# A change to a kernel

A Trainium2 kernel in raw Bass. Each change is traced through the code before it is run; then its result is given, and at the end why.

## The inputs

From the reference program:

~~~python
kernel_name = 'mk_seq_preln_d1_jaxref_r8_e7e0e7'
~~~

The reference program's inputs, by name, type and shape:

~~~text
L0_attn_x: float32 [8, 512, 128]
L0_attn_Wq: float32 [128, 1024]
L0_attn_bq: float32 [1024]
L0_attn_Wkv: float32 [128, 2048]
L0_attn_bkv: float32 [2048]
L0_attn_Wo: float32 [1024, 128]
L0_attn_bo: float32 [128]
L0_ffn_w1s: float32 [128, 512]
L0_ffn_w2s: float32 [128, 512]
L0_ffn_w3s: float32 [512, 128]
L0_ffn_W1: float32 [8, 128, 512]
L0_ffn_W2: float32 [8, 128, 512]
L0_ffn_W3: float32 [8, 512, 128]
L0_ffn_Wg: float32 [128, 8]
~~~

## The kernel

This version passes the check below. Parts that the changes do not touch are left out, as marked.

~~~python
from contextlib import ExitStack
import concourse.bass as bass
from concourse import mybir
F32 = mybir.dt.float32
F32R = mybir.dt.float32r
BF16 = mybir.dt.bfloat16
F16 = mybir.dt.float16
U32 = mybir.dt.uint32
I32 = mybir.dt.int32
ALU = mybir.AluOpType
ACT = mybir.ActivationFunctionType
AX_X = mybir.AxisListType.X
P = 128
BATCH, SEQ, EMB = 8, 512, 128
HEADS, DHEAD = 16, 64
HALF = DHEAD // 2
GROUP = P // HALF
GROUPS = HEADS // GROUP
QT = SEQ // P
UNITS = [[(0, 0), (1, 0), (1, 1)], [(2, k) for k in range(3)], [(3, k) for k in range(4)]]
NU = len(UNITS)
STEPS = GROUP * NU
BSTEPS = GROUPS * STEPS
GW = GROUP * DHEAD
TILES = BATCH * QT
EPS = 1e-5
EXPERTS, INTER = 8, 512
TOKENS = BATCH * SEQ
ROW = EMB + 1
NOBODY = TOKENS
RTILES = TILES + EXPERTS - 1
SLOTS = RTILES * P
CHUNK = INTER // P
RING = 8
AHEAD = 2
# ... lines 36 to 41 stand in the diff
def chunks_of(hg, last=False):
    kinds = [OT0, OT1, WO]
    kinds += [] if last and hg == GROUPS - 1 else [QB, V01, V23]
    kinds += [] if last and hg >= GROUPS - 2 else [KA, KB, QA]
    kinds += {1: [BACK, LN2] if last else [BACK, LN2, LNT], 2: [LG]}.get(hg, [])
    return sorted(kinds, key=lambda k: (SLOT_OF[k], -k))
def chunks_before(hg, kind, last=False):
    return sum(len(chunks_of(i, last)) for i in range(hg)) + chunks_of(hg, last).index(kind)
CHUNKS_PER_BATCH = sum(len(chunks_of(i)) for i in range(GROUPS))
assert CHUNKS_PER_BATCH % 2 == 0
def chunk_at(b, hg, kind, last=False):
# ... lines 53 to 59 left out
def attention(nc, ctx, x, wqk, wv, wo, bqk, bv, bo, tables, x_res, xn2, logits, xt2_all, zeros_to, consts):
    def sb(name, shape, dt):
        return ctx.enter_context(nc.sbuf_tensor(name, shape, dt))
    def sem(name):
        return ctx.enter_context(nc.semaphore(name))
    NG = GROUPS
    wqk_hi = sb("wqk_hi", [P, NG, 4, P], F16)
    wqk_lo = sb("wqk_lo", [P, NG, 4, P], F16)
    wv_hi = sb("wv_hi", [P, NG, GW], F16)
    wv_lo = sb("wv_lo", [P, NG, GW], F16)
    wo_hi = sb("wo_hi", [P, 2 * NG, EMB], F16)
    wo_lo = sb("wo_lo", [P, 2 * NG, EMB], F16)
    wo_raw = xn2[:, :, :].rearrange("p t r -> p (t r)")[:, 0:2 * NG * EMB].rearrange("p (g m) -> p g m", m=EMB)
    rope = sb("rope", [P, 2, 2, 2, SEQ], F32)
    bqk_s = sb("bqk_s", [P, NG, 4], F32)
# ... lines 75 to 82 stand in the diff
    stats = sb("stats", [P, QT, 6], F32)
    mv = sb("mv", [P, QT, 2], F32)
    veps = sb("veps", [P, QT], F32)
    mhalf = sb("mhalf", [P, QT], F32)
    wait_pad = sb("wait_pad", [P, 1], F32)
    rstd = sb("rstd", [P, QT], F32)
    xn = sb("xn", [P, QT, EMB], F32)
# ... lines 90 to 92 left out
    rstd2 = sb("rstd2", [P, QT], F32)
    xn2_t = sb("xn2_t", [P, QT, EMB], F32)
    xt2 = sb("xt2", [P, SEQ], F32)
    wg_s = sb("wg_s", [P, EXPERTS], F32)
    xt_hi = sb("xt_hi", [P, 2, SEQ], F16)
    xt_lo = sb("xt_lo", [P, 2, SEQ], F16)
    k_half = sb("k_half", [P, 2, SEQ], F32)
# ... lines 100 to 115 stand in the diff
    w_down, wo_down = (down[:, i:i + 1].bitcast(F32) for i in range(2))
    w_pieces = ((wqk_hi, wqk_lo, 0, 1), (wv_hi, wv_lo, 0, 1), (wqk_hi, wqk_lo, 1, 2), (wqk_hi, wqk_lo, 2, NG), (wv_hi, wv_lo, 1, NG))
    def w_piece(k):
        hi, lo, g0, g1 = w_pieces[k]
        first, wide = (0, 4 * P) if hi is wqk_hi else (NG * 4 * P, GW)
# ... lines 121 to 126 stand in the diff
    negmax = sb("negmax", [P, 2, QT, GROUP], F32)
    rowsum = sb("rowsum", [P, 2, QT, GROUP], F32)
    recip = sb("recip", [P, QT, GROUP], F32)
    o_sb = sb("o_sb", [P, QT, GW], F32)
    ot_hi = sb("ot_hi", [P, 2, QT, P], F16)
    ot_lo = sb("ot_lo", [P, 2, QT, P], F16)
    with ExitStack() as pctx:
        ps_s = pctx.enter_context(nc.psum_tensor("ps_s", [P, 2, 512], F32))
        ps_pt = pctx.enter_context(nc.psum_tensor("ps_pt", [P, 2, 512], F32))
        ps_o = pctx.enter_context(nc.psum_tensor("ps_o", [P, 2, 2, GW], F32))
        ps_m = pctx.enter_context(nc.psum_tensor("ps_m", [P, 2, 512], F32))
        in_qkv = sem("in_qkv")
        in_rope = sem("in_rope")
        in_w = sem("in_w")
# ... lines 141 to 146 left out
        wsplit = sem("wsplit")
# ... lines 148 to 166 left out
        rhi = sem("rhi")
        rlo = sem("rlo")
        stacked = [sem(f"stacked{h}") for h in range(GROUP)]
        wsum = sem("wsum")
        wnorm = sem("wnorm")
        scaling = sem("scaling")
        scaled = sem("scaled")
        wosum = sem("wosum")
# ... lines 175 to 181 stand in the diff
        maxed = sem("maxed")
        expd = sem("expd")
        turned = sem("turned")
        pthi = sem("pthi")
        ptlo = sem("ptlo")
        pvd = sem("pvd")
# ... lines 188 to 197 left out
        def tiles_of(u):
            blocks = UNITS[u]
            return [(i, slice(P * min(n for n, b in enumerate(blocks) if b[0] == i),
                              P * (1 + max(n for n, b in enumerate(blocks) if b[0] == i))))
                    for i in sorted({b[0] for b in blocks})]
        def place(j):
            return j % NU, (j % STEPS) // NU, (j // STEPS) % 2
        @block.sync
        def _(sp):
            xr = x.rearrange("b (t p) e -> p (b t) e", p=P)
            sp.dma_start(x_res[:, QT:2 * QT, :], xr[:, 0:QT, :]).then_inc(in_x0, 16)
            sp.dma_start(w_raw[:, 0:4 * NG * P], wqk).then_inc(in_qkv, 16)
            sp.dma_start(w_raw[:, 4 * NG * P:4 * NG * P + NG * GW], wv).then_inc(in_qkv, 16)
            sp.dma_start(ident[:, :], tables["ident"]).then_inc(in_qkv, 16)
# ... lines 212 to 218 stand in the diff
            for name in next_consts:
                sp.dma_start(consts[name][:, :], tables[name]).then_inc(in_next, 16)
            sp.dma_start(x_res[:, 2 * QT:, :], xr[:, QT:, :]).then_inc(in_x, 16)
            def stack_head(G, h):
                used = STEPS * (G - 1) + NU * (h + 1)
                if not isinstance(G, int):
                    used = sp.snap(used)
                if h == 0:
                    sp.wait_ge(rlo, 2 * G + 2)
# ... lines 228 to 237 stand in the diff
            def save_xn2(b):
                dst = xn2[:, bass.ds(b * QT, QT), 0:EMB] if isinstance(b, int) else xn2_slot(b)
                x_off = b * (P * SEQ) if isinstance(b, int) else sp.snap(b * (P * SEQ))
                sp.wait_ge(ln2, 13 * b + 13)
                sp.dma_start(dst, xn2_t[:, :, :]).then_inc(xn2_saved, 16)
                x_dst = bass.AP(tensor=xt2_all.tensor, offset=x_off, ap=[[SEQ, P], [1, SEQ]])
# ... lines 244 to 248 left out
            def batch(b, last):
                for hg in range(NG - 1 if last else NG):
                    for h in range(GROUP):
# ... lines 252 to 256 left out
            for h in range(GROUP):
# ... lines 258 to 267 left out
        def _(pool):
            nc.gpsimd.memset(mhalf[:, :], -0.5).then_inc(const, 1)
            nc.gpsimd.memset(ones_f[:, :], 1.0).then_inc(const, 1)
# ... lines 271 to 277 left out
            def rstd_of(b):
                if 0 < b:
                    pool.wait_ge(ln, 13 * b + 8)
                    nc.gpsimd.tensor_scalar(veps[:, :], mv[:, :, 1], EPS, X_UP ** -2, ALU.add, ALU.mult).then_inc(ln, 1)
                pool.wait_ge(ln, 13 * b + 9)
                nc.gpsimd.tensor_tensor(rstd[:, :], veps[:, :], mhalf[:, :], ALU.pow).then_inc(ln_rstd, 1)
            def rstd2_of(b):
                if b < BATCH:
                    pool.wait_ge(ln2, 13 * b + 8)
                    nc.gpsimd.tensor_scalar(veps2[:, :], mv2[:, :, 1], EPS, 1.0, ALU.add, ALU.mult).then_inc(ln2, 1)
                pool.wait_ge(ln2, 13 * b + 9)
                nc.gpsimd.tensor_tensor(rstd2[:, :], veps2[:, :], mhalf[:, :], ALU.pow).then_inc(ln2_rstd, 1)
            def normalised(out, slot, mv, rstd, ln, ln_rstd, n):
# ... lines 291 to 295 left out
                nc.gpsimd.tensor_tensor(out[:, :, :], out[:, :, :], by_row(rstd[:, :]), ALU.mult).then_inc(ln, 2)
# ... lines 297 to 305 left out
            def k_products(G):
                for ab in range(2):
                    pool.wait_ge(kbd, 2 * G + ab + 1)
                    nc.gpsimd.tensor_tensor(prod[:, 0, ab, :, :], k_half[:, ab:ab + 1, :].broadcast_to([P, 2, SEQ]),
                                            rope[:, 0, ab, :, :], ALU.mult).then_inc(kmul, 1)
            def q_first(G):
                pool.wait_ge(qad, G - 1)
                pool.wait_ge(radd, 2 * G)
                nc.gpsimd.tensor_tensor(prod[:, 1, 0, :, :], qa_half[:, :].unsqueeze(1).broadcast_to([P, 2, SEQ]),
                                        rope[:, 1, 0, :, :], ALU.mult).then_inc(qam, 1)
            def rotate(G, kq):
                if kq:
                    pool.wait_ge(qam, G)
                pool.wait_ge(qmul if kq else kmul, G + 3 if kq else 2 * G + 2)
                pool.wait_ge(rlo, 2 * (G - 1) + kq + 1)
                nc.gpsimd.tensor_tensor(rot[:, kq, :, :], prod[:, kq, 0, :, :], prod[:, kq, 1, :, :],
# ... lines 322 to 340 stand in the diff
                high(G, 1)
                q_low(G)
                if norm is not None:
                    norm_rows(norm)
                if next_k:
                    q_first(G + 1)
# ... lines 347 to 350 left out
                    rotate(G + 1, 0)
                    high(G + 1, 0)
                    k_low(G + 1)
            def batch(b, last):
                for hg in range(NG):
                    if not (last and hg == NG - 1):
# ... lines 357 to 363 stand in the diff
            high(1, 0)
            k_low(1)
            for b in range(BATCH):
                batch(b, b == BATCH - 1)
            rstd2_of(BATCH)
        @block.scalar
        def _(act):
# ... lines 371 to 377 stand in the diff
            def xt_high(b, at):
                m, bank = at
                act.wait_ge(chunk, m + 1)
                nc.scalar.copy(xt_hi[:, b % 2, :], ps_m[:, bank, :]).then_inc(xt_h, 1)
            def xt2_copy(b, at):
                m, bank = at
                act.wait_ge(chunk, m + 1)
                act.wait_ge(xt2_saved, 16 * b + 16)
                nc.scalar.copy(xt2[:, :], ps_m[:, bank, :]).then_inc(xt2d, 1)
            def high(G, kq):
                act.wait_ge(radd, 2 * G + kq + 1)
                nc.scalar.copy(halves[G % 2][:, :, kq, :], rot[:, kq, :, :]).then_inc(rhi, 1)
            def k_bias(G, ab, hg, at, first):
                m, bank = at
                act.wait_ge(chunk, m + 1)
                if not first:
                    act.wait_ge(kmul, 2 * (G - 1) + ab + 1)
                nc.scalar.activation(k_half[:, ab, :], ps_m[:, bank, :], ACT.Identity, bias=bqk_s[:, hg, ab:ab + 1]).then_inc(kbd, 1)
            def q_bias(G, hg, at):
# ... lines 397 to 399 left out
                nc.scalar.activation(qa_half[:, :], ps_m[:, bank, :], ACT.Identity, bias=bqk_s[:, hg, QA:QA + 1]).then_inc(qad, 1)
            def v_first(G, c, par, at, first):
                m, bank = at
                act.wait_ge(chunk, m + 1)
                if not first:
                    act.wait_ge(pvd, STEPS * (G - 1) + 3)
                nc.scalar.activation(v_parts[:, par, 0, 2 * c:2 * c + 2, :].rearrange("p t d -> p (t d)"), ps_m[:, bank, :],
                                     ACT.Copy, scale=V_DOWN).then_inc(v1, 1)
            def exp(n, j):
                u, h, par = place(j)
# ... lines 410 to 416 stand in the diff
                u = j % NU
                act.wait_ge(turned, n + 4)
                act.wait_ge(pvd, n + 1)
                nc.scalar.copy(pt_hi[u][:, :, :].rearrange("p k q -> p (k q)"),
                               ps_pt[:, j % 2, 0:len(UNITS[u]) * P]).then_inc(pthi, 1)
            def ot_copy(c, at):
                m, bank = at
                act.wait_ge(chunk, m + 1)
                nc.scalar.copy(ot_hi[:, :, 2 * c:2 * c + 2, :].rearrange("p f t q -> p f (t q)"),
                               ps_m[:, bank, :].rearrange("p (f q) -> p f q", f=2)).then_inc(otd, 1)
# ... lines 427 to 447 left out
                                k_bias(G + 1, kind, (hg + 2) % NG, chunk_at(b, hg, kind, last), False)
                        if hg == 1 and t == SLOT_OF[LN2]:
                            xt2_copy(b, chunk_at(b, hg, LN2, last))
                        if hg == 1 and not last and t == SLOT_OF[LNT]:
                            xt_high(b + 1, chunk_at(b, hg, LNT, last))
            xt_high(0, first_chunk(0))
# ... lines 454 to 468 stand in the diff
            for ab in range(2):
                k_bias(1, ab, 1, first_chunk(8 + ab), False)
            high(0, 1)
            for k in range(3, len(w_pieces)):
                w_high(k)
            act.wait_ge(woscaled, 1)
            nc.scalar.activation(wo_hi[:, :, :], wo_raw, ACT.Copy, scale=wo_up).then_inc(woh, 1)
# ... lines 476 to 484 left out
        def _(dve):
# ... lines 486 to 499 left out
            def ln_veps(n, mv, veps, ln, shrink):
                dve.wait_ge(ln, 13 * n + 8)
                nc.vector.tensor_scalar(veps[:, :], mv[:, :, 1], EPS, shrink, ALU.add, ALU.mult).then_inc(ln, 1)
            def ln_apply(slot, n, out, mv, rstd, ln, ln_rstd):
                dve.wait_ge(ln_rstd, n + 1)
                xs = x_res[:, bass.ds(slot * QT, QT), :]
                for t in range(QT):
                    nc.vector.tensor_scalar(out[:, t, :], xs[:, t, :], mv[:, t, 0:1], rstd[:, t:t + 1],
                                            ALU.subtract, ALU.mult).then_inc(ln, 1)
            def take_logits(b, at):
                m, bank = at
                dve.wait_ge(chunk, m + 1)
                nc.vector.tensor_copy(logits[:, bass.ds(b * QT, QT), :].rearrange("p t e -> p (t e)"),
                                      ps_m[:, bank, 0:QT * EXPERTS]).then_inc(lgd, 1)
            def xt_low(b, bank):
                dve.wait_ge(xt_h, b + 1)
                nc.vector.tensor_tensor(xt_lo[:, b % 2, :], ps_m[:, bank, :], xt_hi[:, b % 2, :], ALU.subtract).then_inc(xt_l, 1)
            def q_products(G, ab, hg, at, first):
                m, bank = at
                dve.wait_ge(chunk, m + 1)
                if not first:
                    dve.wait_ge(radd, 2 * G)
                nc.vector.scalar_tensor_tensor(
# ... lines 523 to 535 stand in the diff
                    if i:
                        dve.wait_ge(ready, min(i, 4))
                    kinds = {} if then is None else {"op1": then}
                    nc.vector.tensor_scalar(out, src, x, y, op, **kinds).then_inc(ready, 1)
                dve.wait_ge(ready, 6)
                nc.vector.tensor_scalar(down[:, k:k + 1], n[4], 23, None, ALU.logical_shift_left).then_inc(ready, 1)
                nc.vector.tensor_scalar(up[:, k:k + 1], n[5], 23, None, ALU.logical_shift_left).then_inc(ready, 1)
                dve.wait_ge(ready, 8)
            def w_low(k):
                hi, lo, raw = w_piece(k)
                dve.wait_ge(wsplit_hi, k + 1)
                nc.vector.scalar_tensor_tensor(out=lo, in0=raw, scalar=w_up, in1=hi, op0=ALU.mult, op1=ALU.subtract).then_inc(wsplit, 1)
            def v_low(G, c, par, bank):
                dve.wait_ge(v1, 2 * G + c + 1)
                vp = v_parts[:, par, :, 2 * c:2 * c + 2, :].rearrange("p k t d -> p k (t d)")
                nc.vector.scalar_tensor_tensor(out=vp[:, 1, :], in0=ps_m[:, bank, :], scalar=V_DOWN, in1=vp[:, 0, :],
                                               op0=ALU.mult, op1=ALU.subtract).then_inc(v2, 1)
# ... lines 553 to 560 stand in the diff
                dve.wait_ge(pthi, n + 1)
                nc.vector.tensor_tensor(pt_lo[u][:, :, :].rearrange("p k q -> p (k q)"), ps_pt[:, j % 2, 0:len(UNITS[u]) * P],
                                        pt_hi[u][:, :, :].rearrange("p k q -> p (k q)"), ALU.subtract).then_inc(ptlo, 1)
            def reciprocals(g, par):
                dve.wait_ge(expd, STEPS * g + STEPS + 3)
                nc.vector.reciprocal(recip[:, :, :], rowsum[:, par, :, :]).then_inc(rec, 1)
                dve.wait_ge(rec, g + 1)
            def normalise(g, c):
                dve.wait_ge(pvd, STEPS * g + (STEPS - NU + 1 if c == 0 else STEPS) + 3)
                nc.vector.tensor_tensor(
                    o_sb[:, 2 * c:2 * c + 2, :].rearrange("p t (h d) -> p (t h) d", d=DHEAD),
                    ps_o[:, c, :, :].rearrange("p t (h d) -> p (t h) d", d=DHEAD),
                    recip[:, 2 * c:2 * c + 2, :].rearrange("p t h -> p (t h)").unsqueeze(2).broadcast_to([P, 2 * GROUP, DHEAD]),
                    ALU.mult).then_inc(normed, 1)
            def ot_low(G, c, at):
# ... lines 576 to 578 left out
                nc.vector.tensor_tensor(ot_lo[:, :, 2 * c:2 * c + 2, :].rearrange("p f t q -> p f (t q)"),
                                        ps_m[:, bank, :].rearrange("p (f q) -> p f q", f=2), hi, ALU.subtract).then_inc(otl, 1)
            def accumulate(hg, ordinal, at):
                m, bank = at
                dve.wait_ge(chunk, m + 1)
                if hg == 0:
                    nc.vector.tensor_scalar(acc[:, :], ps_m[:, bank, :], bias_col[:, :], None, ALU.add).then_inc(added, 1)
                else:
                    dve.wait_ge(added, ordinal + 1)
                    nc.vector.tensor_tensor(acc[:, :], ps_m[:, bank, :], acc[:, :], ALU.add).then_inc(added, 1)
            def residual(slot, at):
# ... lines 590 to 592 left out
                nc.vector.scalar_tensor_tensor(out=xs, in0=ps_m[:, bank, :], scalar=o_down[:, :], in1=xs, op0=ALU.mult,
                                               op1=ALU.add).then_inc(resd, 1)
# ... lines 595 to 628 left out
                        if hg == 2 and t == SLOT_OF[LG]:
                            take_logits(b, chunk_at(b, hg, LG, last))
                        if hg == 0 and t == 3 and not last:
                            ln_stats(b + 2, b + 1, stats, mv, ln)
                        if hg == 1 and not last and t == SLOT_OF[LNT]:
                            xt_low(b + 1, chunk_at(b, hg, LNT, last)[1])
            dve.wait_ge(in_x0, 16)
# ... lines 636 to 653 stand in the diff
            for c in range(2):
                v_low(0, c, 0, first_chunk(5 + c)[1])
            for kq in range(2):
                dve.wait_ge(qmul if kq else kmul, 2)
                nc.vector.tensor_tensor(rot[:, kq, :, :], prod[:, kq, 0, :, :], prod[:, kq, 1, :, :], ALU.add).then_inc(radd, 1)
# ... lines 659 to 670 stand in the diff
            dve.wait_ge(bsum, 1)
            nc.vector.scalar_tensor_tensor(out=bias_col[:, :], in0=ps_s[:, 0, 0:1], scalar=bo_s[:, :], in1=o_up[:, :],
                                           op0=ALU.add, op1=ALU.mult).then_inc(biased, 1)
            dve.wait_ge(woh, 1)
            nc.vector.scalar_tensor_tensor(out=wo_lo[:, :, :], in0=wo_raw, scalar=wo_up, in1=wo_hi[:, :, :],
                                           op0=ALU.mult, op1=ALU.subtract).then_inc(wol, 1)
            for n in range(3):
# ... lines 678 to 694 left out
        def _(pe):
# ... lines 696 to 730 left out
            def project_qk(kind, hg, bank, x):
                split3(ps_m[:, bank, :], wqk_hi[:, hg, kind, :], wqk_lo[:, hg, kind, :], xt_hi[:, x, :], xt_lo[:, x, :]).then_inc(chunk, 1)
            def project_v(c, hg, bank, x):
                for u in range(2):
                    t = 2 * c + u
                    last = split3(ps_m[:, bank, u * GW:(u + 1) * GW], xt_hi[:, x, t * P:(t + 1) * P], xt_lo[:, x, t * P:(t + 1) * P],
# ... lines 737 to 744 left out
            def turn_x(b, xn, ln, bank):
                pe.wait_ge(ln, 13 * b + 13)
                for t in range(QT):
                    last = nc.tensor.transpose(ps_m[:, bank, t * P:(t + 1) * P], xn[:, t, :], ident[:, :])
                last.then_inc(chunk, 1)
            def router(b, bank):
                pe.wait_ge(xt2d, b + 1)
                for t in range(QT):
                    last = nc.tensor.matmul(ps_m[:, bank, t * EXPERTS:(t + 1) * EXPERTS], xt2[:, t * P:(t + 1) * P], wg_s[:, :],
                                            start=True, stop=True)
                last.then_inc(chunk, 1)
            def turn_o(c, n_norm, bank):
                pe.wait_ge(normed, n_norm)
                for u in range(2):
                    for f in range(2):
                        k = 2 * f + u
                        last = nc.tensor.transpose(ps_m[:, bank, k * P:(k + 1) * P], o_sb[:, 2 * c + u, f * P:(f + 1) * P], ident[:, :])
                last.then_inc(chunk, 1)
            def out_project(hg, f, bank):
                w = 2 * hg + f
                return split3(ps_m[:, bank, :], wo_hi[:, w, :], wo_lo[:, w, :], ot_hi[:, f, :, :].rearrange("p t q -> p (t q)"),
                              ot_lo[:, f, :, :].rearrange("p t q -> p (t q)"), start=(f == 0), stop=(f == 1))
            def turn_back(bank):
                for t in range(QT):
                    last = nc.tensor.transpose(ps_m[:, bank, t * P:(t + 1) * P], acc[:, t * P:(t + 1) * P], ident[:, :])
                last.then_inc(chunk, 1)
            def scores(n, j, g):
# ... lines 772 to 787 stand in the diff
                pe.wait_ge(expd, n + 4)
                pe.wait_ge(ptlo, n + 1)
                for k in range(len(UNITS[u])):
                    last = nc.tensor.transpose(ps_pt[:, j % 2, k * P:(k + 1) * P], probs[u][:, k * P:(k + 1) * P], ident[:, :])
                last.then_inc(turned, 1)
            def values(n, j, g):
                u, h, par = place(j)
# ... lines 795 to 799 left out
                for blk, (i, k) in enumerate(UNITS[u]):
                    out = ps_o[:, i // 2, i % 2, h * DHEAD:(h + 1) * DHEAD]
                    for pt, parts in ((pt_hi[u], (0, 1)), (pt_lo[u], (0,))):
                        for v in parts:
                            last = nc.tensor.matmul(out, pt[:, blk, :], v_parts[:, par, v, k, h * DHEAD:(h + 1) * DHEAD],
# ... lines 805 to 841 left out
                                issue(kind, g, hg, b, chunk_at(b, hg, kind, last)[1])
                        if t == SLOT_OF[WO] - 1:
                            bank_read(WO, g, hg, b, last)
                            pe.wait_ge(otl, 2 * g + 2)
                            out_project((hg + NG - 1) % NG, 0, wo_bank)
                        values(n, j, g)
# ... lines 848 to 855 stand in the diff
            for m, (kind, hg, read, value) in enumerate((
                    (KB, 0, xt_l, 1), (QA, 0, kbd, 1), (QB, 0, kbd, 2), (V01, 0, qmul, 1),
                    (V23, 0, qmul, 2), (QA, 1, v2, 1), (KA, 1, v2, 2), (KB, 1, qmul, 3))):
                if kind == V01:
                    pe.wait_ge(wsplit, 2)
                if kind == QA and hg == 1:
# ... lines 862 to 868 stand in the diff
            pe.wait_ge(wosum, 1)
            nc.tensor.matmul(ps_s[:, 1, 0:1], ones_f[:, :], w_sum[:, 1:2], start=True, stop=True).then_inc(wonorm, 1)
            pe.wait_ge(wsplit, len(w_pieces))
            pe.wait_ge(biased, 1)
            pe.wait_ge(wol, 1)
            for n in range(3):
# ... lines 875 to 891 left out
def mixture(nc, ctx, x_res, xn2, logits, xt2_all, routed, base, w_shared, w_experts, consts, out):
    def sb(name, shape, dt):
        return ctx.enter_context(nc.sbuf_tensor(name, shape, dt))
    def sem(name):
        return ctx.enter_context(nc.semaphore(name))
    E, T = EXPERTS, TILES
    WALL = 3 * INTER
    PIECE = INTER // 2
    ws_hi = sb("ws_hi", [P, WALL], F32R)
    ws_lo = sb("ws_lo", [P, WALL], F32R)
    w_raw = sb("w_raw", [P, 2, WALL], F32)
    we = sb("we", [P, 2, E, WALL], F32R)
    we_hi, we_lo = we[:, 0, :, :], we[:, 1, :, :]
    ident, tri, ones, rev, tile_no, token_no = (consts[n] for n in ("ident", "tri", "ones_b", "rev", "tile_no", "token_no"))
# ... lines 906 to 920 left out
    xt_raw = sb("xt_raw", [P, 2, SEQ], F32)
    xt_hi = sb("fxt_hi", [P, 2, SEQ], F32R)
    xt_lo = sb("fxt_lo", [P, 2, SEQ], F32R)
# ... lines 924 to 938 left out
    in_w = [sem(f"fin_w{i}") for i in range(2)]
# ... lines 940 to 984 left out
    def _(sp):
        for v in range(2):
# ... lines 987 to 989 left out
            sp.dma_start(w_raw[:, v, :], w_experts[v]).then_inc(in_w[v], 16)
# ... lines 991 to 994 left out
        def pair(k, last):
            for v in range(2):
                b = 2 * k + v
                if not last:
                    e_off = (b + 2) * (P * WALL)
                    x_off = (b + 3) * (P * SEQ)
                    sp.wait_ge(sxl, b + 1)
                    sp.dma_start(xt_raw[:, v, :], bass.AP(tensor=xt2_all.tensor, offset=x_off, ap=[[SEQ, P], [1, SEQ]])
                                 ).then_inc(in_x[v], 16)
                    sp.wait_ge(wlo, b + 1)
                    sp.dma_start(w_raw[:, v, :], bass.AP(tensor=w_experts.tensor, offset=e_off, ap=[[WALL, P], [1, WALL]])
                                 ).then_inc(in_w[v], 16)
            for v in range(2):
                b = 2 * k + v
                dst, src = base[bass.ds(b * SEQ, SEQ), :], x_res[:, bass.ds((b + 1) * QT, QT), :]
                dst = dst.rearrange("(t p) e -> p t e", p=P)
# ... lines 1011 to 1013 left out
                sp.dma_start(dst, src).then_inc(based, 16)
# ... lines 1015 to 1031 left out
    def _(pool):
        nc.gpsimd.memset(yt[:, 1, :], 0.0).then_inc(zero, 1)
        pool.wait_ge(slotted, 2)
        for b in range(BATCH):
# ... lines 1036 to 1040 left out
            for first in range(0, WALL, PIECE):
                part = slice(first, first + PIECE)
                ins = nc.gpsimd.tensor_tensor(we_lo[:, b, part], w_raw[:, b % 2, part], we_hi[:, b, part].bitcast(F32), ALU.subtract)
# ... lines 1044 to 1072 left out
    def _(act):
# ... lines 1074 to 1087 left out
        def w_high(k, v):
            act.wait_ge(in_w[v], 16 * k + 16)
            e = 2 * k + v
            nc.scalar.copy(we_hi[:, bass.ds(e, 1), :].rearrange("p o w -> p (o w)"), w_raw[:, v, :]).then_inc(whi, 1)
# ... lines 1092 to 1142 left out
    def _(dve):
# ... lines 1144 to 1161 left out
        link(V.tensor_reduce(top[:, :], lg, AX_X, ALU.max))
        link(V.tensor_tensor(hit[:, :, :], lg, by_t(top), ALU.is_equal))
        link(V.tensor_tensor(hit[:, :, :], hit[:, :, :], by_e(rev), ALU.mult))
        link(V.tensor_reduce(top[:, :], hit[:, :, :], AX_X, ALU.max))
# ... lines 1166 to 1175 left out
        src, d = 0, 1
        while d < T:
            V.tensor_copy(cum[1 - src][:, :, 0:d], cum[src][:, :, 0:d])
            link(V.tensor_tensor(cum[1 - src][:, :, d:], cum[src][:, :, d:], cum[src][:, :, 0:T - d], ALU.add))
            src, d = 1 - src, 2 * d
        link(V.tensor_tensor(excl[:, :, :], counts, cum[src][:, :, :], ALU.subtract))
        link(V.tensor_scalar(count_i[:, :], cum[src][:, :, T - 1], float(P - 1), None, ALU.add))
# ... lines 1183 to 1185 left out
        while d < E:
            V.tensor_copy(ends[1 - esrc][:, 0:d], ends[esrc][:, 0:d])
            link(V.tensor_tensor(ends[1 - esrc][:, d:], ends[esrc][:, d:], ends[esrc][:, 0:E - d], ALU.add))
# ... lines 1189 to 1191 left out
        link(V.scalar_tensor_tensor(out=hit[:, :, :], in0=by_e(starts), scalar=float(P), in1=hit[:, :, :],
                                    op0=ALU.mult, op1=ALU.add))
        link(V.tensor_tensor(hit[:, :, :], hit[:, :, :], hot[:, :, :], ALU.mult))
        link(V.tensor_reduce(slot_f[:, :], hit[:, :, :], AX_X, ALU.add))
# ... lines 1196 to 1199 left out
        link(V.tensor_reduce(owner_f[:, :], past[:, :, :], AX_X, ALU.add))
        V.tensor_scalar(owner[:, :], owner_f[:, :], float(E - 1), None, ALU.min).then_inc(owned, 1)
        def multiply(s, p):
            dve.wait_ge(sg, s + 1)
            V.tensor_tensor(hid[:, p, :], ps_h[:, p, 1, :], gate[:, p, :], ALU.mult).then_inc(shm, 1)
# ... lines 1205 to 1207 left out
        def add_shared(b):
            dve.wait_ge(syt, b + 3)
            xs = x_res[:, bass.ds((b + 1) * QT, QT), :].rearrange("p t e -> p (t e)")
            V.tensor_tensor(xs, ps_t[:, :], xs, ALU.add).then_inc(sr, 1)
# ... lines 1212 to 1234 left out
        def row_multiply(j, v):
            dve.wait_ge(rg, j + 1)
            V.tensor_tensor(hid[:, v % 2, :], ps_h[:, v % 2, 1, :], gate[:, v % 2, :], ALU.mult).then_inc(rhm, 1)
# ... lines 1238 to 1240 left out
        def add_rows(j, k, v):
            dve.wait_ge(ry, j + 1)
            dve.wait_ge(gin[v], 16 * k + 16)
            V.tensor_tensor(res[:, v, :], ps_y[:, v % 2, 0:EMB], res[:, v, :], ALU.add).then_inc(rp, 1)
            dve.wait_ge(rp, j + 1)
            V.tensor_tensor(res[:, v, :], ps_y[:, v % 2, EMB:2 * EMB], res[:, v, :], ALU.add).then_inc(ra, 1)
# ... lines 1247 to 1264 left out
    def _(pe):
        pe.sem_inc(syc, 2)
        pe.sem_inc(syt, 1)
        def split3(o, a_hi, a_lo, b_hi, b_lo, start, stop, skip=False):
            nc.tensor.matmul(o, a_hi, b_hi, start=start, stop=False, skip_group_check=skip)
            nc.tensor.matmul(o, a_hi, b_lo, start=False, stop=False, skip_group_check=skip)
            return nc.tensor.matmul(o, a_lo, b_hi, start=False, stop=stop, skip_group_check=skip)
# ... lines 1272 to 1275 left out
        def hidden(s, v, c):
            pe.wait_ge(shm, s + 1)
            for w in range(2):
                cols = slice(w * INTER + c * P, w * INTER + (c + 1) * P)
                last = split3(ps_h[:, c % 2, w, :], ws_hi[:, cols], ws_lo[:, cols], xt_hi[:, v, :], xt_lo[:, v, :], True, True)
# ... lines 1281 to 1288 left out
        def turn_y(b, v):
            pe.wait_ge(sye, b + 3)
            pe.wait_ge(sr, b + 2)
            for i in range(QT):
                last = nc.tensor.transpose(ps_t[:, i * P:(i + 1) * P], yt[:, v, i * P:(i + 1) * P], ident[:, :])
# ... lines 1294 to 1321 left out
        def turn_rows(j, k, v):
            pe.wait_ge(rin[v % RING], 16 * k + 16)
            pe.wait_ge(rxl, j + 1)
            nc.tensor.transpose(ps_x[:, 0:P], rows[:, v % RING, 0:EMB], ident[:, :]).then_inc(rxt, 1)
# ... lines 1326 to 1332 left out
        def turn_hidden(j, v):
            pe.wait_ge(rhm, j + 3)
            pe.wait_ge(rhl, j + 1)
            for c in range(CHUNK):
                last = nc.tensor.transpose(ps_t[:, c * P:(c + 1) * P], hid[:, v % 2, c * P:(c + 1) * P], ident[:, :])
            last.then_inc(rht, 1)
        def row_project(j, v, e):
            pe.wait_ge(rhl, j + 2)
            pe.wait_ge(ra, j + 1)
            for c in range(CHUNK):
                cols = slice(c * P, (c + 1) * P)
                w3 = slice(2 * INTER + c * EMB, 2 * INTER + (c + 1) * EMB)
                both = we[:, :, bass.ds(e, 1), w3].rearrange("p s o w -> p s (o w)")
                nc.tensor.matmul(ps_y[:, v % 2, 0:2 * EMB].rearrange("p (s w) -> p s w", s=2), ht_hi[:, v % 2, cols], both,
                                 start=(c == 0), stop=False)
                last = nc.tensor.matmul(ps_y[:, v % 2, 0:EMB], ht_lo[:, v % 2, cols],
# ... lines 1349 to 1375 left out
def build(nc, t, out):
# ... lines 1377 to 1379 left out
    xt2_all = dram("xt2_all", [BATCH + 1, P, SEQ])
    with ExitStack() as ctx:
        sb = lambda name, shape, dt: ctx.enter_context(nc.sbuf_tensor(name, shape, dt))
# ... lines 1383 to 1385 left out
        consts = {"ident": sb("ident", [P, P], F32), "tri": sb("tri", [P, P], BF16), "ones_b": sb("ones_b", [P, P], BF16),
                  "rev": sb("rev", [P, EXPERTS], F32),
                  "tile_no": sb("tile_no", [P, RTILES], F32), "token_no": sb("token_no", [P, TILES], U32)}
        with ExitStack() as actx:
            attention(nc, actx, t["x_in"], t["wqk"], t["wv"], t["wo"], t["bqk"], t["bv"], t["bo"], t, x_res, xn2, logits,
# ... lines 1391 to 1394 left out
def kernel(**inputs):
    import numpy as np
# ... lines 1397 to 1399 left out
    a = {k: np.ascontiguousarray(v) for k, v in inputs.items()}
    D, H = DHEAD, HEADS
    def halves(w):
        w = w.reshape(w.shape[0], GROUPS, GROUP, 2, HALF)
        return w.transpose(0, 1, 3, 2, 4).reshape(w.shape[0], GROUPS, 2, P)
    wq, wkv = a["L0_attn_Wq"], a["L0_attn_Wkv"]
    wqk = np.concatenate([halves(wkv[:, :H * D]), halves(wq)], axis=2).reshape(P, -1)
    bqk = np.concatenate([halves(a["L0_attn_bkv"][None, :H * D]), halves(a["L0_attn_bq"][None])], axis=2)
    inv = (np.float32(1.0) / np.float32(10000.0) ** (np.arange(0, D, 2, dtype=np.float32) / np.float32(D))).astype(np.float32)
# ... lines 1409 to 1423 stand in the diff
        w3 = np.moveaxis(w3.reshape(*lead, CHUNK, P, EMB), -3, -2).reshape(*lead, P, CHUNK * EMB)
        return np.concatenate([w1, w2, w3], axis=-1)
    arrays.update({
        "wg": a["L0_ffn_Wg"], "w_shared": expert(a["L0_ffn_w1s"], a["L0_ffn_w2s"], a["L0_ffn_w3s"]),
        "w_experts": expert(a["L0_ffn_W1"], a["L0_ffn_W2"], a["L0_ffn_W3"]),
        "tri": (q < k).astype(ml_dtypes.bfloat16), "ones_b": np.ones((P, P), ml_dtypes.bfloat16),
        "rev": np.tile(np.arange(EXPERTS, 0, -1, dtype=np.float32), (P, 1)),
        "tile_no": np.tile(np.arange(RTILES, dtype=np.float32), (P, 1)),
        "token_no": (np.arange(TILES)[None, :] * P + np.arange(P)[:, None]).astype(np.uint32),
    })
    arrays = {k: np.ascontiguousarray(v) for k, v in arrays.items()}
    nc = _bacc.Bacc("TRN2", target_bir_lowering=False, num_devices=1)
    t = {k: nc.dram_tensor(k + "_dram", v.shape, _mybir.dt.from_np(v.dtype), kind="ExternalInput").ap() for k, v in arrays.items()}
# ... lines 1437 to 1440 left out
~~~

## The check

Each version is built for the chip and then run in the instruction-level simulator with its race detector on. The run must end, and the outputs must be finite and agree with the reference within bounds. A version can fail by a data race, a semaphore race, a deadlock, NaN or inf, wrong values, a read of memory that it has not written, or a refusal by the build. The simulator fills memory that was never written with NaN and refuses most reads of bytes that still belong to an earlier tile. The race detector takes semaphore waits and drains, with what follows from them, as order. Queue order serves between TensorE's matmuls and transposes, except in the row-tile case below; on another engine it does not order a compute instruction's write after an earlier compute instruction's read, whatever the distance. It also counts as data races, when nothing orders them, two engines on one PSUM bank and 32-partition quadrant, reads included; two matmuls from different row tiles of one tiling mode into one bank and quadrant; and two Pool instructions in which different Q7 cores both read or both write the same 16 partitions, the cores being counted from each operand's start partition. A wait on an engine's compute instruction covers its earlier compute instructions. Most reads of SBUF or PSUM bytes last written under another tensor's name are refused, padding included.

## Change 1, to the kernel above

~~~diff
--- before.py
+++ after.py
@@ -36,6 +36,8 @@
 NEG = -1e30
 X_UP = 2.0 ** 12
 V_DOWN = 2.0 ** -16
+ROPE_DOWN = 2.0 ** -16
+SCORE_UP = DHEAD ** 0.5 * (X_UP * ROPE_DOWN) ** 2
 KA, KB, QA, QB, OT0, OT1, V01, V23, WO, BACK, LNT, LN2, LG = range(13)
 SLOT_OF = {QB: 0, OT0: 1, OT1: 2, BACK: 3, LNT: 7, QA: 4, KA: 5, KB: 6, WO: 8, V01: 9, V23: 10, LN2: 11, LG: 11}
 FIRST_CHUNKS = 10
@@ -75,8 +77,7 @@
     bv_s = sb("bv_s", [P, 2 * NG], F32)
     bo_s = sb("bo_s", [P, 1], F32)
     ident = consts["ident"]
-    ident_b = sb("ident_b", [P, P], BF16)
-    causal = sb("causal", [P, P], BF16)
+    causal = sb("causal", [P, SEQ], BF16)
     zero_row = sb("zero_row", [P, ROW], F32)
     bias_col = sb("bias_col", [P, 1], F32)
     acc = sb("acc", [P, SEQ], F32)
@@ -100,16 +101,16 @@
     qa_half = sb("qa_half", [P, SEQ], F32)
     prod = sb("prod", [P, 2, 2, 2, SEQ], F32)
     rot = sb("rot", [P, 2, 2, SEQ], F32)
-    halves = [sb(f"halves{i}", [P, 2, 4, SEQ], F32R) for i in range(2)]
-    stack = [sb(f"stack{h}", [P, 3, SEQ], F32R) for h in range(GROUP)]
+    halves = [sb(f"halves{i}", [P, 2, 4, SEQ], F16) for i in range(2)]
+    stack = [sb(f"stack{h}", [P, 3, SEQ], F16) for h in range(GROUP)]
     v_parts = sb("v_parts", [P, 2, 2, QT, GW], F16)
-    w_raw = halves[1][:, :, :, :].rearrange("p a k s -> p (a k s)").bitcast(F32)[:, 0:NG * (4 * P + GW)]
-    w_sum = sb("w_sum", [P, 2], F32)
+    w_raw = sb("aw_raw", [P, NG * (4 * P + GW)], F32)[:, :]
+    w_sum = sb("w_sum", [P, 3], F32)
     ones_f = sb("ones_f", [P, P], F32)
     expo = sb("expo", [P, 2, 6], I32)
     up = sb("up", [P, 2], I32)
     down = sb("down", [P, 2], I32)
-    rope_down = sb("rope_down", [P, 1], F32)
+    exp_down = sb("exp_down", [P, 1], F32)
     o_up = sb("o_up", [P, 1], F32)
     o_down = sb("o_down", [P, 1], F32)
     w_up, wo_up = (up[:, i:i + 1].bitcast(F32) for i in range(2))
@@ -121,6 +122,7 @@
         flat = (lambda t: t[:, g0:g1, :, :].rearrange("p g k m -> p (g k m)")) if hi is wqk_hi else (
             lambda t: t[:, g0:g1, :].rearrange("p g m -> p (g m)"))
         return flat(hi), flat(lo), w_raw[:, first + g0 * wide:first + g1 * wide]
+    masked = [sb(f"masked{u}", [P, len(UNITS[u]) * P], F32) for u in range(NU)]
     probs = [sb(f"probs{u}", [P, len(UNITS[u]) * P], F32) for u in range(NU)]
     pt_hi = [sb(f"pt_hi{u}", [P, len(UNITS[u]), P], F16) for u in range(NU)]
     pt_lo = [sb(f"pt_lo{u}", [P, len(UNITS[u]), P], F16) for u in range(NU)]
@@ -175,7 +177,6 @@
         wonorm = sem("wonorm")
         woscaling = sem("woscaling")
         woscaled = sem("woscaled")
-        roped = sem("roped")
         v1 = sem("v1")
         v2 = sem("v2")
         scored = sem("scored")
@@ -212,7 +213,7 @@
             sp.dma_start(bqk_s[:, :, :], bqk).then_inc(in_qkv, 16)
             sp.dma_start(rope[:, :, :, :, :], tables["rope"]).then_inc(in_rope, 16)
             for dst, src in ((wo_raw.rearrange("p g m -> p (g m)"), wo), (bv_s[:, :], bv),
-                             (bo_s[:, :], bo.rearrange("(e o) -> e o", o=1)), (ident_b[:, :], tables["ident_b"]),
+                             (bo_s[:, :], bo.rearrange("(e o) -> e o", o=1)),
                              (causal[:, :], tables["causal"]), (wg_s[:, :], tables["wg"])):
                 sp.dma_start(dst, src).then_inc(in_w, 16)
             next_consts = [name for name in consts if name != "ident"]
@@ -228,10 +229,10 @@
                 if not isinstance(G, int) or G > 0:
                     sp.wait_ge(scored, used)
                 for ab in range(2):
-                    src = halves[G % 2][HALF * h:HALF * (h + 1), ab, :, :].bitcast(F32)
-                    dst = stack[h][HALF * ab:HALF * (ab + 1), :, :].bitcast(F32)
+                    src = halves[G % 2][HALF * h:HALF * (h + 1), ab, :, :]
+                    dst = stack[h][HALF * ab:HALF * (ab + 1), :, :]
                     sp.dma_start(dst, src[:, 0:3, :]).then_inc(stacked[h], 16)
-                    low = stack[h][2 * HALF + HALF * ab:2 * HALF + HALF * (ab + 1), :, :].bitcast(F32)
+                    low = stack[h][2 * HALF + HALF * ab:2 * HALF + HALF * (ab + 1), :, :]
                     back = bass.AP(tensor=src.tensor, offset=src.offset + 3 * SEQ,
                                    ap=[list(src.ap[0]), [-SEQ, 3], [1, SEQ]])
                     sp.dma_start(low, back).then_inc(stacked[h], 16)
@@ -322,19 +323,17 @@
                                         ALU.add).then_inc(radd, 1)
             def high(G, kq):
                 pool.wait_ge(radd, 2 * G + kq + 1)
-                if G == 1:
-                    pool.wait_ge(wsplit, len(w_pieces))
                 if G > 1:
                     for h in range(GROUP):
                         pool.wait_ge(stacked[h], 64 * (G - 1))
                 nc.gpsimd.tensor_copy(halves[G % 2][:, :, kq, :], rot[:, kq, :, :]).then_inc(rhi, 1)
             def k_low(G):
                 pool.wait_ge(rhi, 2 * G + 1)
-                nc.gpsimd.tensor_tensor(halves[G % 2][:, :, 3, :], rot[:, 0, :, :], halves[G % 2][:, :, 0, :].bitcast(F32),
+                nc.gpsimd.tensor_tensor(halves[G % 2][:, :, 3, :], rot[:, 0, :, :], halves[G % 2][:, :, 0, :],
                                         ALU.subtract).then_inc(rlo, 1)
             def q_low(G):
                 pool.wait_ge(rhi, 2 * G + 2)
-                nc.gpsimd.tensor_tensor(halves[G % 2][:, :, 2, :], rot[:, 1, :, :], halves[G % 2][:, :, 1, :].bitcast(F32),
+                nc.gpsimd.tensor_tensor(halves[G % 2][:, :, 2, :], rot[:, 1, :, :], halves[G % 2][:, :, 1, :],
                                         ALU.subtract).then_inc(rlo, 1)
             def group_work(G, norm=None, norm2=None, next_k=True):
                 rotate(G, 1)
@@ -357,7 +356,7 @@
                         group_work(NG * b + hg + 1, b + 1 if hg == 0 and not last else None,
                                    b if hg == 1 else None, not (last and hg == NG - 2))
             rstd_of(0)
-            pool.wait_ge(roped, 2)
+            pool.wait_ge(in_rope, 16)
             k_products(0)
             k_products(1)
             rotate(1, 0)
@@ -371,7 +370,9 @@
             act.sem_inc(expd, 3)
             act.wait_ge(in_qkv, 64)
             squares = rot[:, :, :, :].rearrange("p k h s -> p (k h s)").bitcast(BF16)
-            nc.scalar.activation(squares[:, 0:NG * (4 * P + GW)], w_raw, ACT.Square, accum_out=w_sum[:, 0:1]).then_inc(wsum, 1)
+            nc.scalar.activation(squares[:, 0:4 * NG], bqk_s[:, :, :].rearrange("p g k -> p (g k)"), ACT.Square,
+                                 accum_out=w_sum[:, 2:3]).then_inc(wsum, 1)
+            nc.scalar.activation(squares[:, 4 * NG:4 * NG + NG * (4 * P + GW)], w_raw, ACT.Square, accum_out=w_sum[:, 0:1]).then_inc(wsum, 1)
             def w_high(k):
                 hi, _, raw = w_piece(k)
                 nc.scalar.activation(hi, raw, ACT.Copy, scale=w_up).then_inc(wsplit_hi, 1)
@@ -410,7 +411,8 @@
                 act.wait_ge(maxed, n + 1)
                 act.wait_ge(turned, n + 1)
                 for i, cols in tiles_of(u):
-                    last = nc.scalar.activation(probs[u][:, cols], ps_s[:, j % 2, cols], ACT.Exp, bias=negmax[:, par, i, h:h + 1],
+                    last = nc.scalar.activation(probs[u][:, cols], masked[u][:, cols], ACT.Exp, bias=negmax[:, par, i, h:h + 1],
+                                                scale=-1.0,
                                                 accum_out=rowsum[:, par, i, h:h + 1])
                 last.then_inc(expd, 1)
             def pt_high(n, j):
@@ -454,15 +456,13 @@
             act.wait_ge(scaled, 1)
             for k in range(2):
                 w_high(k)
-            act.wait_ge(in_rope, 16)
-            nc.scalar.activation(rope[:, 0, :, :, :], rope[:, 0, :, :, :], ACT.Copy, scale=rope_down[:, :]).then_inc(roped, 1)
             act.wait_ge(scaled, 2)
             for ab in range(2):
                 k_bias(0, ab, 0, first_chunk(1 + ab), True)
             w_high(2)
             for c in range(2):
                 v_first(0, c, 0, first_chunk(5 + c), True)
-            act.wait_ge(in_w, 96)
+            act.wait_ge(in_w, 80)
             nc.scalar.activation(probs[2][:, :].bitcast(BF16).rearrange("p (g m) -> p g m", m=EMB), wo_raw, ACT.Square,
                                  accum_out=w_sum[:, 1:2]).then_inc(wosum, 1)
             high(0, 0)
@@ -523,13 +523,13 @@
                     out=prod[:, 1, ab, :, :], in0=ps_m[:, bank, :].rearrange("p (o s) -> p o s", o=1).broadcast_to([P, 2, SEQ]),
                     scalar=bqk_s[:, hg, QA + ab:QA + ab + 1], in1=rope[:, 1, ab, :, :],
                     op0=ALU.add, op1=ALU.mult).then_inc(qmul, 1)
-            def scales(k, norm, done, ready):
+            def scales(k, norm, done, ready, least):
                 dve.wait_ge(done, 1)
                 n = [expo[:, k, i:i + 1] for i in range(6)]
                 steps = ((n[0], norm.bitcast(I32), 23, None, ALU.arith_shift_right, None),
                          (n[1], n[0], 1, None, ALU.add, None),
                          (n[2], n[1], 1, None, ALU.arith_shift_right, None),
-                         (n[3], n[2], 13, -1, ALU.max, ALU.mult),
+                         (n[3], n[2], least, -1, ALU.max, ALU.mult),
                          (n[4], n[3], -1, 49, ALU.mult, ALU.add),
                          (n[5], n[3], 205, None, ALU.add, None))
                 for i, (out, src, x, y, op, then) in enumerate(steps):
@@ -553,8 +553,11 @@
             def rowmax(n, j):
                 u, h, par = place(j)
                 dve.wait_ge(scored, n + 1)
+                dve.wait_ge(expd, n + 1)
                 for i, cols in tiles_of(u):
-                    last = nc.vector.tensor_reduce(negmax[:, par, i, h:h + 1], ps_s[:, j % 2, cols], AX_X, ALU.max, negate=True)
+                    last = nc.vector.tensor_tensor_reduce(
+                        out=masked[u][:, cols], in0=ps_s[:, j % 2, cols], in1=causal[:, SEQ - P * (i + 1):], scale=exp_down[:, :],
+                        scalar=3.0e38, op0=ALU.add, op1=ALU.min, accum_out=negmax[:, par, i, h:h + 1])
                 last.then_inc(maxed, 1)
             def pt_low(n, j):
                 u = j % NU
@@ -636,18 +639,15 @@
             ln_stats(1, 0, stats, mv, ln)
             ln_veps(0, mv, veps, ln, X_UP ** -2)
             ln_apply(1, 0, xn, mv, rstd, ln, ln_rstd)
-            scales(0, ps_m[:, 1, 0:1], wnorm, scaling)
-            nc.vector.tensor_scalar(rope_down[:, :], w_down, 1.0 / X_UP, None, ALU.mult).then_inc(scaled, 1)
+            scales(0, ps_m[:, 1, 0:1], wnorm, scaling, 40)
+            nc.vector.tensor_scalar(exp_down[:, :], w_down, w_down, -1.0 / SCORE_UP, ALU.mult, ALU.mult).then_inc(scaled, 1)
             w_low(0)
             xt_low(0, 0)
             bqk_flat = bqk_s[:, :, :].rearrange("p g k -> p (g k)")
             nc.vector.tensor_scalar(bqk_flat, bqk_flat, w_up, X_UP, ALU.mult, ALU.mult).then_inc(scaled, 1)
             w_low(1)
             dve.wait_ge(in_rope, 16)
-            dve.wait_ge(scaled, 1)
-            rope_q = rope[:, 1, :, :, :].rearrange("p a h s -> p (a h s)")
-            nc.vector.tensor_scalar(rope_q, rope_q, rope_down[:, :], None, ALU.mult).then_inc(roped, 1)
-            dve.wait_ge(roped, 2)
+            dve.wait_ge(scaled, 2)
             for ab in range(2):
                 q_products(0, ab, 0, first_chunk(3 + ab), True)
             w_low(2)
@@ -659,12 +659,12 @@
             q_products(1, 0, 1, first_chunk(7), False)
             for kq in range(2):
                 dve.wait_ge(rhi, kq + 1)
-                nc.vector.tensor_tensor(halves[0][:, :, 2 if kq else 3, :], rot[:, kq, :, :], halves[0][:, :, kq, :].bitcast(F32),
+                nc.vector.tensor_tensor(halves[0][:, :, 2 if kq else 3, :], rot[:, kq, :, :], halves[0][:, :, kq, :],
                                         ALU.subtract).then_inc(rlo, 1)
-            dve.wait_ge(in_w, 96)
+            dve.wait_ge(in_w, 80)
             for k in range(3, len(w_pieces)):
                 w_low(k)
-            scales(1, ps_s[:, 1, 0:1], wonorm, woscaling)
+            scales(1, ps_s[:, 1, 0:1], wonorm, woscaling, 13)
             nc.vector.tensor_scalar(o_up[:, :], w_up, wo_up, X_UP * V_DOWN, ALU.mult, ALU.mult).then_inc(woscaled, 1)
             nc.vector.tensor_scalar(o_down[:, :], w_down, wo_down, 1.0 / (X_UP * V_DOWN), ALU.mult, ALU.mult).then_inc(woscaled, 1)
             dve.wait_ge(woscaled, 2)
@@ -772,16 +772,14 @@
                 u, h, _ = place(j)
                 if u == 0:
                     pe.wait_ge(stacked[h], 64 * (g + 1))
-                pe.wait_ge(expd, n + 2)
+                if n >= 2:
+                    pe.wait_ge(maxed, n - 1)
                 st = stack[h]
                 for i, cols in tiles_of(u):
                     q0, w = i * P, (i + 1) * P
                     for part in (1, 2):
-                        nc.tensor.matmul(ps_s[:, j % 2, cols], st[:, part, q0:q0 + P], st[:, 0, 0:w], start=(cols.start == 0 and part == 1),
-                                         stop=False, skip_group_check=True)
-                for i, cols in tiles_of(u):
-                    last = nc.tensor.matmul(ps_s[:, j % 2, cols][:, i * P:(i + 1) * P], ident_b[:, :], causal[:, :], start=False,
-                                            stop=True, skip_group_check=True)
+                        last = nc.tensor.matmul(ps_s[:, j % 2, cols], st[:, part, q0:q0 + P], st[:, 0, 0:w],
+                                                start=(part == 1), stop=(part == 2))
                 last.then_inc(scored, 1)
             def turn_p(n, j):
                 u = j % NU
@@ -848,8 +846,9 @@
             pe.wait_ge(const, 7)
             pe.wait_ge(in_qkv, 64)
             turn_x(0, xn, ln, 0)
-            pe.wait_ge(wsum, 1)
-            nc.tensor.matmul(ps_m[:, 1, 0:1], ones_f[:, :], w_sum[:, 0:1], start=True, stop=True).then_inc(wnorm, 1)
+            pe.wait_ge(wsum, 2)
+            nc.tensor.matmul(ps_m[:, 1, 0:1], ones_f[:, :], w_sum[:, 2:3], start=True, stop=False)
+            nc.tensor.matmul(ps_m[:, 1, 0:1], ones_f[:, :], w_sum[:, 0:1], start=False, stop=True).then_inc(wnorm, 1)
             pe.wait_ge(wsplit, 1)
             pe.wait_ge(xt_l, 1)
             project(KA, 0, 1)
@@ -862,7 +861,7 @@
                     pe.wait_ge(wsplit, 3)
                 pe.wait_ge(read, value)
                 project(kind, hg, m % 2)
-            pe.wait_ge(in_w, 96)
+            pe.wait_ge(in_w, 80)
             for k in range(2 * NG):
                 last = nc.tensor.matmul(ps_s[:, 0, 0:1], wo_raw[:, k, :], bv_s[:, k:k + 1], start=(k == 0), stop=(k == 2 * NG - 1))
             last.then_inc(bsum, 1)
@@ -1409,15 +1408,15 @@
     ang = np.arange(SEQ, dtype=np.float32)[:, None] * inv[None, :]
     cos, sin = (np.tile(f(ang).astype(np.float32).T, (GROUP, 1)) for f in (np.cos, np.sin))
     rope = np.stack([np.stack([np.stack([cos, sin], 1), np.stack([-sin, cos], 1)], 1) * s
-                     for s in (np.float32(1.0), np.float32(D ** -0.5))], 1).astype(np.float32)
+                     for s in (np.float32(ROPE_DOWN), np.float32(ROPE_DOWN))], 1).astype(np.float32)
     import ml_dtypes
     q, k = np.arange(P)[:, None], np.arange(P)[None, :]
     arrays = {
         "x_in": a["L0_attn_x"], "wqk": wqk, "wv": wkv[:, H * D:],
         "wo": a["L0_attn_Wo"].reshape(2 * GROUPS, P, EMB).transpose(1, 0, 2).reshape(P, -1),
         "bqk": bqk[0].transpose(2, 0, 1), "bv": a["L0_attn_bkv"][H * D:].reshape(2 * GROUPS, P).T, "bo": a["L0_attn_bo"],
-        "rope": rope, "ident": np.eye(P, dtype=np.float32), "ident_b": np.eye(P).astype(ml_dtypes.bfloat16),
-        "causal": np.where(k > q, NEG, 0.0).astype(ml_dtypes.bfloat16),
+        "rope": rope, "ident": np.eye(P, dtype=np.float32),
+        "causal": np.concatenate([np.zeros((P, SEQ - P)), np.where(k > q, NEG, 0.0)], 1).astype(ml_dtypes.bfloat16),
     }
     def expert(w1, w2, w3):
         lead = w1.shape[:-2]
~~~

### Trace

1. The diff in order.
   - Constants: ROPE_DOWN = 2^-16 and SCORE_UP are new.
   - `causal` widens to [P, 512] BF16; `ident_b` goes.
   - `halves` and `stack` become F16. `w_raw` leaves `halves[1]` for its own "aw_raw". `w_sum` gets a third column, `exp_down` replaces `rope_down`, and `masked[u]` is new.
   - Semaphore `roped` goes. `in_w` carries one DMA fewer, with waits 96 → 80.
   - Stack DMAs lose their bitcasts, and pool `high` loses a wsplit wait.
   - ACT squares the bias as well, `wsum` reaches 2, and exp reads `masked` with scale -1.
   - `scales` takes `least`. `rowmax` becomes a tensor_tensor_reduce with an expd wait.
   - Rope scaling goes from ACT and DVE.
   - PE `scores` waits on `maxed` and drops the mask matmul. The norm uses two matmuls.
   - Host rope and causal tables change.

2. Space per partition. Added: aw_raw 3072·4 = 12288, masked (3+3+4)·128·4 = 5120, causal 768, w_sum 4. Freed: halves 2·8192 = 16384, stack 4·3072 = 12288, ident_b 256. The net is about -10.7 KB, so space shrinks.

3. Is the `in_w` count right? The tuple now holds wo, bv, bo, causal and wg: five DMAs, 80. The ACT, DVE and PE waits all become 80, so the printed waits can be met. The DVE passes its wait before any rowmax, so `causal` has landed by then.

4. `w_raw` gone from `halves[1]`: does pool `high(1, 0)` still need `wsplit`? That wait kept halves[1] from being overwritten while w_low and w_high read the raw weights. They now read aw_raw, written only by the two SP DMAs and covered by in_qkv 64 (wqk, wv, ident, bqk). The hazard has disappeared along with the wait.

5. Bias squares. `squares` is rot seen as 4096 bf16. The bias result takes 0:16 and the weights 16:3088, inside and disjoint. w_sum columns 2 and 0 are separate. `wsum` counts 2 and PE waits 2. The two matmuls into `ps_m[:, 1, 0:1]` are start=True then start=False in one bank, with `turn_x` in bank 0, so bits set by the first make the second add. The DVE overwrites bqk_s in place only after `scales` waits wnorm, which follows wsum 2, so the ACT read is ordered before it. The later rot writes also follow that chain.

6. Rope. The tables now arrive scaled. Pool waits `in_rope` 16 before k_products; DVE waits `in_rope` 16 before q_products. The removed `roped` ordered the in-place scaling, which is gone. ACT still waits scaled 2 before k_bias.

7. Arithmetic. Rotated K and Q carry w_up·2^12·2^-16, so the raw score is real·(w_up·2^-4)^2. exp_down = -w_down^2/SCORE_UP with SCORE_UP = 8·2^-8, giving -real/8: the dropped D^-0.5 is back. w_up and w_down multiply to 1: exponents 205-n and 49+n sum to 254. With n = 40, w_up = 2^38 and w_down = 2^-38. Then exp_down is -2^-71, about -4e-22, and a masked 1e30 becomes about 4e8, whose negated exp is 0. Range of F16: n is about half the exponent, so w_up·norm < 2^15. A normalised row has norm at most 11.4, so rot is at most about 2^15·11.4·2^-4·√2 ≈ 33000, below 65504; the bias inside the norm keeps this bound nearly unchanged. Hi and lo in fp16 leave about 22 bits.

8. Stack layout. src.ap becomes [4096, 32] and so on in F16 elements, so `src.offset + 3 * SEQ` with step -512 gives k_lo, q_lo, q_hi. Top rows give k_hi, q_hi, q_lo. Part 1 is qhi·khi + qlo·klo, part 2 the cross terms: a full product. Both matmul operands are F16.

9. PSUM groups in unit 0: tile 0 takes columns 0:128, tile 1 128:384, each start then stop. Does tile 1's start clear tile 0's bits? Yes, by the Trainium skill's zero-region rule in its PSUM page, but only bits are cleared, not data, and tile 0's two matmuls are already issued. No later matmul adds to it. The old mask matmul was the reason for one shared start.

10. Bank reuse. scores(n) writes bank j%2, last read by rowmax(n-2). `pe.wait_ge(maxed, n - 1)` means rowmaxes 0..n-2 are done. For n = 2 it needs maxed 1; for n = 383, 382. ACT no longer reads ps_s, so dropping expd leaves no reader unguarded. For n = 0, 1 the earlier reads are bias_col from bank 0 and `scales(1, ps_s[:, 1, 0:1])`; PE waits biased and wol, and wol follows woh, which follows woscaled. Ordered.

11. Masked reuse. rowmax(n) overwrites masked[n%3], last read by exp(n-3). expd starts at 3 through `act.sem_inc(expd, 3)`, so expd >= n+1 means exps 0..n-3 are done. At n = 0, 1, 2 the initial 3 passes; at n = 3 it needs exp(0). negmax from the same parity two groups back is older and covered too. exp(n) waits maxed n+1 before it reads.

12. Deadlock? rowmax(n+3) needs exp(n), which needs rowmax(n) and turn n-3; turn(n) needs exp(n); pt_low(n) needs turn(n). Dependencies run backwards in n only. The order of calls in the main loops is left out.

13. The reduce: in0 is one PSUM tensor, in1 SBUF bf16, both from partition 0, out F32 SBUF. causal[:, 512-128(i+1):] has 128(i+1) columns, matching cols: for i = 0 the triangle alone, for i = 3 384 zeros then the triangle. min with start 3e38 of negated scores gives minus the maximum; exp takes -masked + negmax. The scalar is a [P, 1] pointer plus an immediate. The Trainium skill does not say whether this builder takes a pointer as `scale`, nor how it orders scale and op0; the design needs (in0 + in1)·scale.

14. `if n >= 2` in scores: could n be a register expression? The PE loop header is left out, so this cannot be settled. In the prologue n is 0, 1, 2, plain ints.

15. Weighing. The riskiest new access is masked[u], overwritten by DVE while ACT could read it; `dve.wait_ge(expd, n + 1)` closes it. Bank reuse is closed by the maxed wait. The remaining doubt is the builder's acceptance of the reduce with a pointer scale and of the comparison on n, which no printed line contradicts. A pass is forecast.

Verdict before the run: it passes the check (chance of passing: 77 in 100).

### Result

The version failed with a semaphore race.

~~~text
SemaphoreRace: Pool (I-807) increments semaphore 129:rhi from 2 to 3 and is not ordered after DVE (I-5033)'s wait for it >= 2, which can be met by Activation (I-1895) (incremented it to 2) and also by this update: on hardware the wait may pass after either.
~~~

## Trying a fix

Activation's `high(0, 0)` and `high(0, 1)` raise `rhi` to 2, the count DVE awaits before subtracting in its `kq` loop; Pool's `high(1, 0)` raises it to 3. Change 1 deleted Pool's `wsplit` wait for five. `w_low(3)` and `w_low(4)` follow that loop on DVE, so this wait had also ordered Pool behind it; step 4 weighed only the raw weights. `rotate(1, 0)` waits for just one `rlo`. The same gap endangers `rlo`: Pool's `k_low(1)` could supply the second count that SP's `stack_head(0, 0)` awaits, before DVE's second subtraction. A repair must order Pool after both DVE subtractions. Waiting for `rlo` 2 before `high(1, 0)` covers both semaphores; waiting for `rhi` 2 would leave `rlo` open.

~~~diff
--- before.py
+++ after.py
@@ -361,4 +361,5 @@
             k_products(1)
             rotate(1, 0)
+            pool.wait_ge(rlo, 2)
             high(1, 0)
             k_low(1)
~~~

Before Pool's new wait only DVE raises `rlo`, and each raise follows its `rhi` wait, so both Pool increments become ordered. The wait asks for less than the old `wsplit` count of five, which lay later on DVE, so a new deadlock is unlikely. No space or count changes. The remaining risk is a fault hidden by this one, such as the reduce's arithmetic, F16 range or an ordering in left-out lines. Chance of passing: 80 in 100.

The patched version passed the check.

The pass confirms that the wait cures the `rhi` race. The `rlo` gap never appeared in a message, so no run tested it alone, and the calls of `stack_head` are left out, so `stack_head(0, 0)` is a guess; the patched version was not run on a chip. The try asks that Pool follow both DVE subtractions; by the rule below only `k_low(1)` must, and for `high(1, 0)` a wait for `rhi` 2 is enough. So `rhi` 2 before `high(1, 0)` and `rlo` 2 before `k_low(1)` would also do, with less order (not run).

## Why change 1 failed

The deciding rule, from the tools: for a wait for at least a count, an increment that it did not count is safe if ordered after the wait, or after the increments counted. The removed wait gave the first order.

A chip could be harmed (not run): the Trainium skill's architecture page says the engines synchronise only through semaphores. If Pool's copy finished before ACT's `high(0, 1)`, DVE's wait for 2 could pass, and DVE could subtract `halves[0][:, :, 1, :]` before ACT had written it.

The trace in hindsight. Step 4 went wrong. It asked only which bytes the removed wait protected and ended "The hazard has disappeared along with the wait." That is true of the raw weights. It was assumed, unchecked, that the wait ordered nothing else.

Following `wsplit` back to the DVE instruction that brings it to its last count, and reading which waits DVE passes before it, would have shown the rest. So would a list of every instruction that raises `rhi`, with its engine.

No step traced `rhi`, `rlo` or `radd` through the start-up; step 12 looked only for deadlock. Step 15 ranked `masked[u]` as the riskiest new access, and its remaining doubts, the builder's reduce and the comparison on `n`, proved harmless: the patched version keeps both and passes. The recounted sums in steps 2, 7 and 10 hold.

To carry over. When a wait is removed, list every wait that the awaited engine had passed by then, and check that each semaphore increment by the unblocked instructions is still ordered after the other engines' waits for lower values, or after the increments that those waits count.
